# Aggregation matmuls of the fast path split into 64×64 tiles, with a new PSUM layout and one four-dimensional evacuation per feature chunk

A Trainium2 kernel in raw Bass, reviewed for correctness before it was run.

## The reference

~~~python
import numpy as np
import jax
import jax.numpy as jnp
def _softmax(x, axis=-1):
    return jax.nn.softmax(x, axis=axis)
def _gelu(x):
    return jax.nn.gelu(x, approximate=True)
def _silu(x):
    return jax.nn.silu(x)
def _sigmoid(x):
    return jax.nn.sigmoid(x)
def _layernorm(x, axis=-1, eps=1e-05):
    m = jnp.mean(x, axis=axis, keepdims=True)
    v = jnp.var(x, axis=axis, keepdims=True)
    return (x - m) / jnp.sqrt(v + eps)
def _scatter_add(tgt, idx, src, axis=0):
    return tgt.at[idx].add(src)
def _segment_sum(src, seg, n):
    return jax.ops.segment_sum(src, seg, n)
kernel_name = 'mk_adj_resnorm_d1_adj_r2_e5d22d'
def setup_inputs(seed: int=0):
    np.random.seed(seed)
    _w = jnp.asarray
    def _rec_inputs():
        import jax
        import jax.numpy as jnp
        _gk = jax.random.key(seed)
        x = 0.0002141 + 1 * jax.random.normal(jax.random.fold_in(_gk, 1), (128, 64, 384), jnp.float32)
        _a = jax.random.bernoulli(jax.random.fold_in(_gk, 2), 0.125, (128, 64, 64))
        _a = jnp.logical_or(_a, jnp.swapaxes(_a, -1, -2))
        _a = jnp.logical_or(_a, jnp.eye(64, dtype=bool))
        adj = _a.astype(jnp.int32)
        return (x, adj)
    x, adj = _rec_inputs()
    def _L0_gnn_setup():
        import jax, jax.numpy as jnp
        import numpy as np
        B, S, HID, DEP, DS, NTYPES = (8, 128, 384, 64, 384, 45)
        NEG = -1000000000.0
        key = jax.random.key(seed)
        ks = jax.random.split(key, 10)
        sc = lambda fan_in: 1.0 / np.sqrt(fan_in)
        return {'h': jax.random.normal(ks[0], (B, S, HID), dtype=jnp.float32), 'dep_type_matrix': jax.random.randint(ks[1], (B, S, S), 0, NTYPES), 'dep_emb_table': jax.random.normal(ks[2], (NTYPES, DEP), dtype=jnp.float32), 'W1_w': jax.random.normal(ks[3], (HID + DEP, DS), dtype=jnp.float32) * sc(HID + DEP), 'W1_b': jnp.zeros((DS,), dtype=jnp.float32), 'W2_w': jax.random.normal(ks[4], (HID + DEP, DS), dtype=jnp.float32) * sc(HID + DEP), 'W2_b': jnp.zeros((DS,), dtype=jnp.float32), 'gcn_w': jax.random.normal(ks[5], (HID, HID), dtype=jnp.float32) * sc(HID), 'gcn_b': jnp.zeros((HID,), dtype=jnp.float32), 'Wo_w': jax.random.normal(ks[6], (DS, HID), dtype=jnp.float32) * sc(DS), 'Wo_b': jnp.zeros((HID,), dtype=jnp.float32)}
    _L0_gnn_all = _L0_gnn_setup()
    _L0_gnn_in = {k: v for k, v in _L0_gnn_all.items() if k in ('dep_emb_table', 'W1_w', 'W1_b', 'W2_w', 'W2_b', 'gcn_w', 'gcn_b', 'Wo_w', 'Wo_b')}
    del _L0_gnn_all
    return {'x': x, 'adj': adj, 'L0_gnn_dep_emb_table': _L0_gnn_in['dep_emb_table'], 'L0_gnn_W1_w': _L0_gnn_in['W1_w'], 'L0_gnn_W1_b': _L0_gnn_in['W1_b'], 'L0_gnn_W2_w': _L0_gnn_in['W2_w'], 'L0_gnn_W2_b': _L0_gnn_in['W2_b'], 'L0_gnn_gcn_w': _L0_gnn_in['gcn_w'], 'L0_gnn_gcn_b': _L0_gnn_in['gcn_b'], 'L0_gnn_Wo_w': _L0_gnn_in['Wo_w'], 'L0_gnn_Wo_b': _L0_gnn_in['Wo_b']}
def reference(x, adj, L0_gnn_dep_emb_table, L0_gnn_W1_w, L0_gnn_W1_b, L0_gnn_W2_w, L0_gnn_W2_b, L0_gnn_gcn_w, L0_gnn_gcn_b, L0_gnn_Wo_w, L0_gnn_Wo_b):
    import jax
    import jax.numpy as jnp
    def _L0_gnn_ref(h, dep_type_matrix, dep_emb_table, W1_w, W1_b, W2_w, W2_b, gcn_w, gcn_b, Wo_w, Wo_b):
        import jax, jax.numpy as jnp
        import numpy as np
        B, S, HID, DEP, DS, NTYPES = (8, 128, 384, 64, 384, 45)
        NEG = -1000000000.0
        adj = dep_type_matrix != 0
        dep_emb = dep_emb_table[dep_type_matrix]
        hi_t = jnp.einsum('bid,de->bie', h, W1_w[:HID])[:, :, None, :] + jnp.einsum('bijd,de->bije', dep_emb, W1_w[HID:]) + W1_b
        hj_t = jnp.einsum('bjd,de->bje', h, W2_w[:HID])[:, None, :, :] + jnp.einsum('bijd,de->bije', dep_emb, W2_w[HID:]) + W2_b
        relevance = jnp.sum(hi_t * hj_t, axis=-1)
        masked = jnp.where(adj, relevance, NEG)
        A = jax.nn.softmax(masked, axis=2)
        h_syn = h
        for _ in range(1):
            aggregated = jnp.einsum('bij,bjd->bid', A, h_syn)
            h_syn = jax.nn.relu(aggregated @ gcn_w + gcn_b)
        return h_syn @ Wo_w + Wo_b
    x = _layernorm(x + _L0_gnn_ref(x, adj, L0_gnn_dep_emb_table, L0_gnn_W1_w, L0_gnn_W1_b, L0_gnn_W2_w, L0_gnn_W2_b, L0_gnn_gcn_w, L0_gnn_gcn_b, L0_gnn_Wo_w, L0_gnn_Wo_b), axis=-1)
    return x
_drawn_inputs = setup_inputs
def setup_inputs(seed=0):
    import zlib
    import numpy as np
    out = dict(_drawn_inputs(seed))
    spreads = {'L0_gnn_W1_b': (0.0, 0.1),
     'L0_gnn_W2_b': (0.0, 0.1),
     'L0_gnn_gcn_b': (0.0, 0.1),
     'L0_gnn_Wo_b': (0.0, 0.1)}
    factors = {}
    for name, (base, spread) in spreads.items():
        noise = np.random.default_rng([zlib.crc32(name.encode()), seed]).standard_normal(out[name].shape)
        drawn = base * np.exp(spread * noise) if base else spread * noise
        out[name] = jnp.asarray(drawn.astype(out[name].dtype))
    for name, factor in factors.items():
        out[name] = (out[name] * factor).astype(out[name].dtype)
    return out
~~~

## The kernel before

This version passed the check below.

Parts that the change does not touch are left out, as marked.

~~~python
from contextlib import ExitStack
import concourse.bass as bass
from concourse import mybir
F32 = mybir.dt.float32
F32R = mybir.dt.float32r
I32 = mybir.dt.int32
ALU = mybir.AluOpType
ACT = mybir.ActivationFunctionType
AX_X = mybir.AxisListType.X
AX_XY = mybir.AxisListType.XY
P = 128
NEG = 1.0e9
EPS = 1e-5
WARM_UP = 3
def gnn_layernorm_kernel(nc, x, x_t, adj, adj_t, edge, biases, w1_t, w2_t, gcn_w, wo_w, wo_b, out):
    HID, TOKENS = x_t.shape
    NODES = adj.shape[2]
    EDIM, NTYPES = edge.shape[0], edge.shape[1] - 2 * HID
    C = HID // P
    PAIRS = 4
    GT = PAIRS * P
    GROUPS = TOKENS // GT
    HALVES = PAIRS // 2
    HW = HID + 2
    assert 2 * NODES == P and GROUPS % 2 == 0 and GROUPS >= 4
    x_rows = x.rearrange("b n d -> (b n) d").rearrange("(g q p) d -> g p q d", q=PAIRS, p=P)
    out_rows = out.rearrange("b n d -> (b n) d").rearrange("(g q p) d -> g p q d", q=PAIRS, p=P)
    xt_cols = x_t.rearrange("(c p) (g t) -> g p c t", p=P, t=GT)
    adj_rows = adj.rearrange("b i j -> (b i) j").rearrange("(g q p) j -> g p q j", q=PAIRS, p=P)
    x_pair = x.rearrange("b n d -> (b n) d").rearrange("(m p) d -> m p d", p=P)
    out_pair = out.rearrange("b n d -> (b n) d").rearrange("(m p) d -> m p d", p=P)
    xt_pair = x_t.rearrange("(c p) (m t) -> m p c t", p=P, t=P)
    adj_pair = adj.rearrange("b i j -> (b i) j").rearrange("(m p) j -> m p j", p=P)
    adjt_pair = adj_t.rearrange("b j i -> (b j) i").rearrange("(m p) i -> m p i", p=P)
    with ExitStack() as ctx:
        def sb(name, shape, dt=F32):
            return ctx.enter_context(nc.sbuf_tensor(name, shape, dt))
        def sem(name):
            return ctx.enter_context(nc.semaphore(name))
        ident = sb("ident", [P, P])
        w1t_sb = sb("w1t_sb", [P, C, HID])
        w2t_sb = sb("w2t_sb", [P, C, HID + 1])
        edge_sb = sb("edge_sb", [EDIM, NTYPES + 2 * HID])
        emb_sb = edge_sb[:, 0:NTYPES]
        w1e_sb = edge_sb[:, NTYPES:NTYPES + HID]
        w2e_sb = edge_sb[:, NTYPES + HID:NTYPES + 2 * HID]
        bias_sb = sb("bias_sb", [P, 3 * C])
        b1_sb, b2_sb, gb_sb = (bias_sb[:, n * C:(n + 1) * C] for n in range(3))
        wob_sb = sb("wob_sb", [P, HID])
        gcn_sb = sb("gcn_sb", [P, C, HID])
        wo_sb = sb("wo_sb", [P, C, HID])
        c1_sb = sb("c1_sb", [P, C])
        c2_sb = sb("c2_sb", [P, C])
        r_sb = sb("r_sb", [P, C])
        k_sb = sb("k_sb", [P, 1])
        m_hi = sb("m_hi", [P, C, HID], F32R)
        m_lo = sb("m_lo", [P, C, HID], F32R)
        gcn_hi = sb("gcn_hi", [P, C, HW], F32R)
        gcn_lo = sb("gcn_lo", [P, C, HW], F32R)
        wo_hi = sb("wo_hi", [P, C, HID], F32R)
        wo_lo = sb("wo_lo", [P, C, HID], F32R)
        xt_sb = sb("xt_sb", [P, 2, C, GT])
        xt_hi = sb("xt_hi", [P, 2, C, GT], F32R)
        xt_lo = sb("xt_lo", [P, 2, C, GT], F32R)
        x_sb = sb("x_sb", [P, 2, PAIRS, HID])
        adj_sb = sb("adj_sb", [P, 2, PAIRS, NODES], I32)
        neg_sb = sb("neg_sb", [P, 2, PAIRS, NODES])
        gt_sb = sb("gt_sb", [P, C, GT])
        hg_sb = sb("hg_sb", [P, 2, PAIRS, HID + 1])
        srow = sb("srow", [P, PAIRS])
        rel = sb("rel", [P, PAIRS, NODES])
        nmax = sb("nmax", [P, PAIRS])
        prob = sb("prob", [P, PAIRS, NODES])
        psum_row = sb("psum_row", [P, PAIRS])
        rsum = sb("rsum", [P, PAIRS])
        attn = sb("attn", [P, PAIRS, P])
        at_sb = sb("at_sb", [P, GT])
        hs_sb = sb("hs_sb", [P, C, GT])
        hs_hi = sb("hs_hi", [P, C, GT], F32R)
        hs_lo = sb("hs_lo", [P, C, GT], F32R)
        y_sb = sb("y_sb", [P, 2, PAIRS, HID])
        stats = sb("stats", [P, PAIRS, 6])
        mv = sb("mv", [P, PAIRS, 2])
        veps = sb("veps", [P, PAIRS])
        mhalf = sb("mhalf", [P, PAIRS])
        eps_sb = sb("eps_sb", [P, PAIRS])
        rstd = sb("rstd", [P, PAIRS])
        nmr = sb("nmr", [P, PAIRS])
        adj_max = sb("adj_max", [P, PAIRS, NODES], I32)
        row_max = sb("row_max", [P, 1])
        all_max = sb("all_max", [1, 1])
        general = sb("general", [1, 1], I32)
        kinds = sb("kinds", [P, NTYPES], I32)
        ones = sb("ones", [P, 1])
        c1_all = sb("c1_all", [P, C, NTYPES])
        c2_all = sb("c2_all", [P, C, NTYPES])
        c12_all = sb("c12_all", [P, C, NTYPES])
        u_all = sb("u_all", [P, C, NTYPES])
        r_all = sb("r_all", [P, C, NTYPES])
        k_all = sb("k_all", [P, NTYPES])
        xu_sb = sb("xu_sb", [P, NTYPES])
        xr_sb = sb("xr_sb", [P, NTYPES])
        onehot = sb("onehot", [P, NODES, NTYPES])
        pick_u = sb("pick_u", [P, NODES])
        pick_r = sb("pick_r", [P, P])
        edges = sb("edges", [P, NODES])
        bank = [ctx.enter_context(nc.psum_tensor(f"bank{i}", [P, 512], F32)) for i in range(8)]
        PROJ_BANK = bank[0:3]
        VALUE_BANK = [bank[0], bank[1], bank[3], bank[2]]
        OUT_BANK = bank[3:7]
        MIX_BANK = bank[4:7]
        score = bank[7]
        M_BANK = bank[4:7]
        C_BANK = bank[2], bank[7]
        edge_loaded = sem("edge_loaded")
        bias_loaded = sem("bias_loaded")
        w12_loaded = [sem(f"w12_loaded{c}") for c in range(C)]
        gcn_loaded = sem("gcn_loaded")
        wob_loaded = sem("wob_loaded")
        wo_loaded = sem("wo_loaded")
        xt0_loaded = sem("xt0_loaded")
        xt_loaded = [sem(f"xt_loaded{i}") for i in range(2)]
        x_loaded = [sem(f"x_loaded{i}") for i in range(2)]
        adj_loaded = [sem(f"adj_loaded{i}") for i in range(2)]
        stored = [sem(f"stored{i}") for i in range(2)]
        max_zero = sem("max_zero")
        adjmax = sem("adjmax")
        rowmax_ready = sem("rowmax_ready")
        rowmax_mm = sem("rowmax_mm")
        allmax_ready = sem("allmax_ready")
        general_ready = sem("general_ready")
        ident_zero = sem("ident_zero")
        ident_ready = sem("ident_ready")
        attn_zero = sem("attn_zero")
        c2_zero = sem("c2_zero")
        c2_mm = sem("c2_mm")
        c1_mm = sem("c1_mm")
        c2_ready = sem("c2_ready")
        c1_ready = sem("c1_ready")
        xt0_hi = sem("xt0_hi")
        xt0_lo = sem("xt0_lo")
        m_mm = sem("m_mm")
        m_hi_ready = sem("m_hi_ready")
        m_lo_ready = sem("m_lo_ready")
# ... lines 145 to 164 left out
        at_ready = sem("at_ready")
        mix_mm = sem("mix_mm")
        hsr = sem("hsr")
        hshi = sem("hshi")
        hslo = sem("hslo")
        hslo1 = sem("hslo1")
        out_mm = sem("out_mm")
        added = sem("added")
        statd = sem("statd")
        aggrd = sem("aggrd")
# ... lines 175 to 208 left out
        def is_general(eng):
            eng.wait_ge(general_ready, 1)
            return eng.value_load(general[0:1, 0:1], min_val=0, max_val=1) > 0
        def f32(ap):
            return ap.bitcast(F32)
        def run(eng, body):
            body(0, 0, True, False)
            with eng.Fori(0, (GROUPS - 2) // 2) as i:
                body(2 * i + 1, 1, False, False)
                body(2 * i + 2, 0, False, False)
            body(GROUPS - 1, 1, False, True)
        def half(g, slot):
            return g // 2 if isinstance(g, int) else (g - slot) // 2
        STORES = [HALVES * (GROUPS // 2), HALVES * (GROUPS // 2 - 1) + PAIRS]
        block = ctx.enter_context(nc.Block())
        @block.sync
        def _(sp):
# ... lines 226 to 228 left out
            for c in range(C):
                sp.dma_start(w2t_sb[:, c, 0:HID], w2_t[c * P:(c + 1) * P]).then_inc(w12_loaded[c], 16)
                sp.dma_start(w1t_sb[:, c], w1_t[c * P:(c + 1) * P]).then_inc(w12_loaded[c], 16)
            sp.dma_start(xt_sb[:, 0, :, 0:GT // 2], xt_cols[0][:, :, 0:GT // 2]).then_inc(xt0_loaded, 16)
            sp.dma_start(gcn_sb[:], gcn_w.rearrange("(c p) n -> p c n", p=P)).then_inc(gcn_loaded, 16)
            sp.dma_start(xt_sb[:, 0, :, GT // 2:GT], xt_cols[0][:, :, GT // 2:GT]).then_inc(xt_loaded[0], 16)
            sp.dma_start(adj_sb[:, 0], adj_rows[0]).then_inc(adj_loaded[0], 16)
            sp.dma_start(xt_sb[:, 1], xt_cols[1]).then_inc(xt_loaded[1], 16)
# ... lines 237 to 240 left out
            def store(g, slot, h):
                qs = slice(2 * h, 2 * h + 2)
                sp.wait_ge(y_ready, HALVES * g + h + 1)
                sp.dma_start(out_rows[g][:, qs], y_sb[:, slot, qs]).then_inc(stored[slot], 16)
            sp.dma_start(x_sb[:, 1], x_rows[1]).then_inc(x_loaded[1], 16)
            with sp.Fori(0, (GROUPS - 2) // 2) as i:
                for par in (1, 0):
# ... lines 248 to 253 left out
                    sp.dma_start(adj_sb[:, 1 - par], adj_rows[g + 1]).then_inc(adj_loaded[1 - par], 16)
                    sp.wait_ge(added, PAIRS * g)
                    sp.dma_start(x_sb[:, 1 - par], x_rows[g + 1]).then_inc(x_loaded[1 - par], 16)
                    for h in range(HALVES):
                        store(g - 1, 1 - par, h)
            for h in range(HALVES):
                sp.wait_ge(y_end, h + 1)
                qs = slice(2 * h, 2 * h + 2)
                sp.dma_start(out_rows[GROUPS - 2][:, qs], y_sb[:, 0, qs]).then_inc(stored[0], 16)
            for q in range(PAIRS):
                if q < 2:
                    sp.wait_ge(y_end, HALVES + q + 1)
                else:
                    sp.wait_ge(y_ready, HALVES * (GROUPS - 2) + q - 1)
                sp.dma_start(out_rows[GROUPS - 1][:, q], y_sb[:, 1, q]).then_inc(stored[1], 16)
# ... lines 269 to 283 left out
        def _(pe):
            def three(acc, a_hi, a_lo, b_hi, b_lo, first, last):
                pe.matmul(acc, a_hi, b_hi, start=first, stop=False)
                pe.matmul(acc, a_hi, b_lo, start=False, stop=False)
                return pe.matmul(acc, a_lo, b_hi, start=False, stop=last)
            def proj(g, par):
                pe.wait_ge(xlo, g + 1)
                for f in range(C):
                    pe.wait_ge(hg_ready, PAIRS if isinstance(g, int) and g == 1 else PAIRS * g + min(f + 1, 2))
                    fs = slice(f * P, (f + 1) * P)
                    for c in range(C):
                        mm = three(PROJ_BANK[f][:, 0:GT], m_hi[:, c, fs], m_lo[:, c, fs],
                                   xt_hi[:, par, c, :], xt_lo[:, par, c, :], c == 0, c == C - 1)
                    mm.then_inc(proj_mm, 1)
            def score_stage(g, par):
                pe.wait_ge(gt_ready, C * (g + 1))
                if not (isinstance(g, int) and g == 0):
                    pe.wait_ge(at_ready, g)
                for q in range(PAIRS):
                    for c in range(C):
                        for h in range(2):
                            ts = slice(q * P + h * NODES, q * P + (h + 1) * NODES)
                            mm = pe.matmul(score[h * NODES:(h + 1) * NODES, ts], gt_sb[:, c, ts],
                                           xt_sb[:, par, c, ts], start=(c == 0), stop=(c == C - 1))
                mm.then_inc(score_mm, 1)
            def value(g, par, q):
                if isinstance(g, int) and g == 0 and q < 2:
                    pe.wait_ge(xt0_lo, 1)
                else:
                    pe.wait_ge(xlo, g + 1)
                if q < 2:
                    if isinstance(g, int) and g == 1:
                        pe.wait_ge(gt_ready, C + q + 1)
                    elif not isinstance(g, int) or g > 0:
                        pe.wait_ge(gt_ready, C * (g - 1) + q + 1)
                elif q == 2 and isinstance(g, int) and g == 1:
                    pe.wait_ge(hg_ready, 3)
                elif q == 3:
                    pe.wait_ge(gt_ready, C * (g + 1))
                ts = slice(q * P, (q + 1) * P)
                for c in range(C):
                    mm = three(VALUE_BANK[q][:, 0:HW], xt_hi[:, par, c, ts], xt_lo[:, par, c, ts],
                               gcn_hi[:, c, :], gcn_lo[:, c, :], c == 0, c == C - 1)
                mm.then_inc(value_mm, 1)
            def turn(g):
                pe.wait_ge(normed, 2 * (g + 1))
                for q in range(PAIRS):
                    mm = pe.transpose(score[:, q * P:(q + 1) * P], attn[:, q, :], ident[:])
                mm.then_inc(turn_mm, 1)
            def mix(g, par):
                pe.wait_ge(at_ready, g + 1)
                pe.wait_ge(hg_ready, PAIRS * (g + 1))
                for f in range(C):
                    if not (isinstance(g, int) and g == 0):
                        pe.wait_ge(added, PAIRS * (g - 1) + f + 2)
                    for q in range(PAIRS):
                        ts = slice(q * P, (q + 1) * P)
                        mm = pe.matmul(MIX_BANK[f][:, ts], hg_sb[:, par, q, f * P:(f + 1) * P], at_sb[:, ts],
                                       start=True, stop=True)
                    mm.then_inc(mix_mm, 1)
            def out_chunk(g, q, c):
                if c == 0:
                    if q > 0:
                        pe.wait_ge(hsr, C * g + q)
                    elif not (isinstance(g, int) and g == GROUPS - 1):
                        pe.wait_ge(hg_ready, PAIRS * (g + 1) + 3)
                ts = slice(q * P, (q + 1) * P)
                acc = OUT_BANK[q][:, 0:HID]
                pe.wait_ge(hshi, C * g + c + 1)
                pe.matmul(acc, hs_hi[:, c, ts], wo_hi[:, c, :], start=(c == 0), stop=False)
                pe.matmul(acc, hs_hi[:, c, ts], wo_lo[:, c, :], start=False, stop=False)
                if c == 1:
                    pe.wait_ge(hslo1, g + 1)
                else:
                    pe.wait_ge(hslo, 2 * g + (1 if c == 0 else 2))
                mm = pe.matmul(acc, hs_lo[:, c, ts], wo_hi[:, c, :], start=False, stop=(c == C - 1))
                if c == C - 1:
                    mm.then_inc(out_mm, 1)
            def c_stage(n, w, done):
                for c in range(C):
                    mm = pe.matmul(C_BANK[n][:, c:c + 1], w[:, c * P:(c + 1) * P], emb_sb[:, 1:2],
                                   start=True, stop=True)
                mm.then_inc(done, 1)
            pe.wait_ge(attn_zero, 1)
            for _ in range(WARM_UP):
                pe.matmul(OUT_BANK[0][:, 0:HID], attn[:, 0, :], attn[:, 0:C, :].rearrange("p q n -> p (q n)"),
                          start=True, stop=True)
            pe.wait_ge(c2_zero, 1)
            for c in range(C):
                pe.wait_ge(w12_loaded[c], 32)
                for d in range(C):
                    mm = pe.matmul(M_BANK[d][:, 0:HID + 1], w1t_sb[:, c, d * P:(d + 1) * P], w2t_sb[:, c, :],
                                   start=(c == 0), stop=(c == C - 1))
                    if c == 0 and d == 0:
                        pe.wait_ge(edge_loaded, 16)
                        c_stage(1, w2e_sb, c2_mm)
                    if c == C - 1:
                        mm.then_inc(m_mm, 1)
                if c == 0:
                    pe.wait_ge(c2_ready, 1)
# ... lines 384 to 395 left out
            for c in range(C):
                mm = pe.matmul(score[:, C:C + 1], c1_sb[:, c:c + 1].to_broadcast([P, P]),
                               c2_sb[:, c:c + 1], start=(c == 0), stop=(c == C - 1))
            mm.then_inc(rk_mm, 1)
            pe.wait_ge(m_lo_ready, C)
            proj(0, 0)
            value(0, 0, 2)
            value(0, 0, 3)
            def body(g, par, first, last):
                score_stage(g, par)
                if first:
                    proj(1, 1)
                    pe.wait_ge(ident_ready, 1)
                    pe.wait_ge(wo_lo_ready, 1)
                else:
                    for q in range(PAIRS):
                        for c in range(C):
                            out_chunk(g - 1, q, c)
                    if not last:
                        value(g + 1, 1 - par, 0)
                turn(g)
                if first:
                    value(1, 1, 0)
                elif not last:
                    value(g + 1, 1 - par, 1)
                mix(g, par)
                if first:
                    value(1, 1, 1)
                elif not last:
                    proj(g + 1, 1 - par)
                if not last:
                    value(g + 1, 1 - par, 2)
                    value(g + 1, 1 - par, 3)
# ... lines 429 to 437 left out
            with pe.If(is_general(pe)):
                for slot in range(2):
                    pe.wait_ge(stored[slot], 1 + 16 * STORES[slot])
                for n, w in enumerate((w1e_sb, w2e_sb)):
                    for c in range(C):
                        mm = pe.matmul(bank[n][:, c * NTYPES:(c + 1) * NTYPES], w[:, c * P:(c + 1) * P], emb_sb,
                                       start=True, stop=True)
                mm.then_inc(c_all_mm, 1)
                pe.wait_ge(c_all_ready, 1)
                pe.wait_ge(c12_ready, 1)
                for n, (w, c_all) in enumerate(((w1t_sb, c2_all), (w2t_sb, c1_all))):
                    for f in range(C):
                        for c in range(C):
                            pe.matmul(bank[2 + n][:, f * NTYPES:(f + 1) * NTYPES], w[:, c, f * P:(f + 1) * P],
                                      c_all[:, c, :], start=(c == 0), stop=(c == C - 1))
                for c in range(C):
                    mm = pe.matmul(bank[4][:, 0:NTYPES], ones[:].to_broadcast([P, P]), c12_all[:, c, :],
                                   start=(c == 0), stop=(c == C - 1))
                mm.then_inc(tables_mm, 1)
                pe.wait_ge(tables_ready, 1)
                with pe.Fori(0, TOKENS // P) as n:
                    pe.wait_ge(pair_xt_loaded, 16 * (n + 1))
                    for f in range(C):
                        for c in range(C):
                            for part in (m_hi, m_lo):
                                pe.matmul(bank[0][:, f * P:(f + 1) * P], f32(part[:, c, f * P:(f + 1) * P]),
                                          xt_sb[:, 0, c, 0:P], start=(c == 0 and part is m_hi),
                                          stop=(c == C - 1 and part is m_lo))
                    for acc, table in ((bank[1][:, 0:HID], gcn_sb), (bank[2][:, 0:NTYPES], u_all),
                                       (bank[3][:, 0:NTYPES], r_all)):
                        for c in range(C):
                            mm = pe.matmul(acc, xt_sb[:, 0, c, 0:P], table[:, c, :],
                                           start=(c == 0), stop=(c == C - 1))
                    mm.then_inc(pair_x_mm, 1)
                    pe.wait_ge(pair_x_ready, n + 1)
                    for c in range(C):
                        pe.matmul(score[:, 0:P], gt_sb[:, c, 0:P], xt_sb[:, 0, c, 0:P], start=(c == 0), stop=False)
                    pe.wait_ge(pair_pick, 6 * n + 3)
                    pe.matmul(score[:, 0:P], pick_r[:], ident[:], start=False, stop=True).then_inc(pair_score_mm, 1)
                    pe.wait_ge(pair_attn, n + 1)
                    pe.transpose(score[:, P:2 * P], attn[:, 0, :], ident[:]).then_inc(pair_turn_mm, 1)
                    pe.wait_ge(pair_at_ready, n + 1)
                    for f in range(C):
                        mm = pe.matmul(bank[4][:, f * P:(f + 1) * P], hg_sb[:, 0, 0, f * P:(f + 1) * P],
                                       at_sb[:, 0:P], start=True, stop=True)
                    mm.then_inc(pair_mix_mm, 1)
                    pe.wait_ge(pair_hs_ready, n + 1)
                    for c in range(C):
                        mm = pe.matmul(bank[5][:, 0:HID], hs_sb[:, c, 0:P], wo_sb[:, c, :],
                                       start=(c == 0), stop=(c == C - 1))
                    mm.then_inc(pair_out_mm, 1)
        @block.scalar
        def _(act):
            act.dma_start(bias_sb[:], biases).then_inc(bias_loaded, 16)
            def split_x(g, slot):
                act.wait_ge(xt_loaded[slot], 16 * (half(g, slot) + 1))
                act.copy(xt_hi[:, slot], xt_sb[:, slot]).then_inc(xhi, 1)
            def project_out(g, chunks=range(C)):
                for f in chunks:
                    act.wait_ge(proj_mm, C * g + f + 1)
                    act.activation(gt_sb[:, f, :], PROJ_BANK[f][:, 0:GT], ACT.Identity,
                                   bias=r_sb[:, f:f + 1]).then_inc(gt_ready, 1)
            def normalise(g, slot, part, pairs):
                act.wait_ge(nmr_ready, part + 1)
                for q in pairs:
                    a = act.activation(y_sb[:, slot, q, :], y_sb[:, slot, q, :], ACT.Identity,
                                       bias=nmr[:, q:q + 1], scale=rstd[:, q:q + 1])
                a.then_inc(y_end, 1)
            act.wait_ge(xt0_loaded, 16)
            act.copy(xt_hi[:, 0, :, 0:GT // 2], xt_sb[:, 0, :, 0:GT // 2]).then_inc(xt0_hi, 1)
            act.wait_ge(gcn_loaded, 16)
            act.copy(gcn_hi[:, :, 0:HID], gcn_sb[:]).then_inc(gcn_hi_ready, 1)
            act.wait_ge(xt_loaded[0], 16)
            act.copy(xt_hi[:, 0, :, GT // 2:GT], xt_sb[:, 0, :, GT // 2:GT]).then_inc(xhi, 1)
            for d in range(C):
                act.wait_ge(m_mm, d + 1)
                act.copy(gcn_hi[:, d, HID:HW],
                         M_BANK[d][:, HID:HID + 1].to_broadcast([P, 2])).then_inc(gcn_hi_ready, 1)
            for d in range(C):
                act.wait_ge(gcn_lo_ready, d + 2)
                act.copy(m_hi[:, d, :], M_BANK[d][:, 0:HID]).then_inc(m_hi_ready, 1)
            split_x(1, 1)
            act.wait_ge(wo_loaded, 16)
            act.copy(wo_hi[:], wo_sb[:]).then_inc(wo_hi_ready, 1)
            act.wait_ge(rk_ready, 1)
            act.wait_ge(bias_loaded, 16)
            project_out(0)
            def body(g, par, first, last):
                if not first and not last:
                    split_x(g + 1, 1 - par)
                if first:
                    project_out(1, (0,))
                act.wait_ge(masked, 3 * (g + 1))
                for q in range(PAIRS):
                    a = act.activation(prob[:, q, :], rel[:, q, :], ACT.Exp, bias=nmax[:, q:q + 1],
                                       accum_out=psum_row[:, q:q + 1])
                a.then_inc(expd, 1)
                if first:
                    project_out(1, (1, 2))
                act.wait_ge(turn_mm, g + 1)
                act.copy(at_sb[:], score[:, 0:GT]).then_inc(at_ready, 1)
                for f in range(C):
                    act.wait_ge(mix_mm, C * g + f + 1)
                    act.activation(hs_sb[:, f, :], MIX_BANK[f][:, 0:GT], ACT.Relu,
                                   bias=gb_sb[:, f:f + 1]).then_inc(hsr, 1)
                if last:
                    normalise(g - 1, 0, 0, (0, 1))
                    normalise(g - 1, 0, 1, (2, 3))
                elif not first:
                    project_out(g + 1)
            run(act, body)
            for q in (0, 1):
                normalise(GROUPS - 1, 1, HALVES + q, (q,))
            with act.If(is_general(act)):
                with act.Fori(0, TOKENS // P) as n:
                    act.wait_ge(pair_rel, 5 * (n + 1))
                    act.activation(prob[:, 0, :], rel[:, 0, :], ACT.Exp, bias=nmax[:, 0:1],
                                   accum_out=psum_row[:, 0:1]).then_inc(pair_exp, 1)
                    act.wait_ge(pair_turn_mm, n + 1)
                    act.copy(at_sb[:, 0:P], score[:, P:2 * P]).then_inc(pair_at_ready, 1)
                    act.wait_ge(pair_mix_mm, n + 1)
                    for f in range(C):
                        a = act.activation(hs_sb[:, f, 0:P], bank[4][:, f * P:(f + 1) * P], ACT.Relu,
                                           bias=gb_sb[:, f:f + 1])
                    a.then_inc(pair_hs_ready, 1)
        @block.vector
        def _(dve):
            def value_out(g, slot, q):
                dve.wait_ge(value_mm, PAIRS * g + q + 1)
                dve.tensor_copy(hg_sb[:, slot, q, :], VALUE_BANK[q][:, 0:HID + 1]).then_inc(hg_ready, 1)
            def add_x(g, slot, q):
                if q == 0:
                    dve.wait_ge(xb, g + 1)
                    dve.wait_ge(stored[slot], 1 + 16 * HALVES * half(g, slot))
                dve.wait_ge(out_mm, PAIRS * g + q + 1)
                dve.tensor_tensor(y_sb[:, slot, q, :], OUT_BANK[q][:, 0:HID], x_sb[:, slot, q, :],
                                  ALU.add).then_inc(added, 1)
            def statistics(g, slot, q):
                dve.wait_ge(added, PAIRS * g + q + 1)
                dve.bn_stats(stats[:, q, :], y_sb[:, slot, q, :]).then_inc(statd, 1)
            def residual(g, slot, q):
# ... lines 579 to 590 left out
            dve.memset(w2t_sb[:, 0, HID:HID + 1], 0.0).then_inc(c2_zero, 1)
            dve.memset(attn[:], 0.0).then_inc(attn_zero, 1)
            dve.memset(adj_max[:], 0).then_inc(max_zero, 1)
            dve.wait_ge(bias_loaded, 16)
            dve.wait_ge(c2_mm, 1)
            dve.tensor_tensor(c2_sb[:], C_BANK[1][:, 0:C], b2_sb, ALU.add)
            dve.tensor_tensor(w2t_sb[:, 1:C, HID], C_BANK[1][:, 1:C], b2_sb[:, 1:C], ALU.add).then_inc(c2_ready, 1)
            halves = [slice(0, GT // 2), slice(GT // 2, GT)]
            dve.wait_ge(xt0_hi, 1)
            dve.tensor_tensor(xt_lo[:, 0, :, halves[0]], xt_sb[:, 0, :, halves[0]], f32(xt_hi[:, 0, :, halves[0]]),
                              ALU.subtract).then_inc(xt0_lo, 1)
            dve.wait_ge(gcn_hi_ready, 1)
# ... lines 603 to 610 left out
            dve.wait_ge(xhi, 1)
            dve.tensor_tensor(xt_lo[:, 0, :, halves[1]], xt_sb[:, 0, :, halves[1]], f32(xt_hi[:, 0, :, halves[1]]),
                              ALU.subtract).then_inc(xlo, 1)
            for d in range(C):
# ... lines 615 to 626 left out
            def body(g, par, first, last):
                dve.wait_ge(hg_ready, PAIRS * (g + 1))
                dve.tensor_scalar(srow[:], hg_sb[:, par, :, HID], k_sb[:, 0:1], None, ALU.add).then_inc(srow_ready, 1)
                dve.wait_ge(score_mm, g + 1)
                dve.wait_ge(negm, g + 1)
                dve.wait_ge(srow_ready, g + 1)
                if not first:
                    dve.wait_ge(expd, g)
                for q in range(PAIRS):
                    for h in range(2):
                        ps = slice(h * NODES, (h + 1) * NODES)
                        a = dve.scalar_tensor_tensor(
                            rel[ps, q, :], score[ps, q * P + h * NODES:q * P + (h + 1) * NODES],
                            srow[ps, q:q + 1], adj_sb[ps, par, q, :], ALU.add, ALU.mult)
                a.then_inc(masked, 1)
                dve.wait_ge(masked, 3 * g + 1)
                dve.tensor_tensor(rel[:], rel[:], neg_sb[:, par], ALU.add).then_inc(masked, 1)
                dve.wait_ge(masked, 3 * g + 2)
                dve.tensor_reduce(nmax[:], rel[:], AX_X, ALU.max, negate=True).then_inc(masked, 1)
                if not first:
                    residual(g - 1, 1 - par, 0)
                if first:
                    dve.wait_ge(max_zero, 1)
                else:
                    dve.wait_ge(adjmax, g)
                dve.tensor_tensor(adj_max[:], adj_max[:], adj_sb[:, par], ALU.max).then_inc(adjmax, 1)
# ... lines 653 to 655 left out
                if first:
                    dve.wait_ge(attn_zero, 1)
                for h in range(2):
                    ps = slice(h * NODES, (h + 1) * NODES)
                    a = dve.tensor_tensor(attn[ps, :, h * NODES:(h + 1) * NODES], prob[ps],
                                          rsum[ps, :].rearrange("p (q o) -> p q o", o=1)
                                          .to_broadcast([NODES, PAIRS, NODES]), ALU.mult)
                a.then_inc(normed, 1)
                if not first:
                    residual(g - 1, 1 - par, 1)
                    dve.wait_ge(statd, PAIRS * (g - 1) + 2)
# ... lines 667 to 670 left out
                if first:
                    value_out(1, 1, 0)
                elif not last:
                    value_out(g + 1, 1 - par, 0)
                    moments((2, 3))
                    normalise(g - 1, 1 - par, 1, (0, 1))
                    value_out(g + 1, 1 - par, 1)
                    normalise(g - 1, 1 - par, 2, (2, 3))
                else:
                    moments((2, 3))
                for f in range(C):
                    dve.wait_ge(hsr, C * g + f + 1)
                    dve.tensor_copy(hs_hi[:, f, :], hs_sb[:, f, :]).then_inc(hshi, 1)
                    if (f != 1) if last else (f == 1):
                        dve.wait_ge(hshi, C * g + f + 1)
                        dve.tensor_tensor(hs_lo[:, f, :], hs_sb[:, f, :], f32(hs_hi[:, f, :]),
                                          ALU.subtract).then_inc(hslo if last else hslo1, 1)
                if first:
                    value_out(1, 1, 1)
                if not last:
                    value_out(g + 1, 1 - par, 2)
                    value_out(g + 1, 1 - par, 3)
# ... lines 693 to 713 left out
            with dve.If(is_general(dve)):
# ... lines 715 to 717 left out
                for n, (c_all, b_sb) in enumerate(((c1_all, b1_sb), (c2_all, b2_sb))):
                    for c in range(C):
                        a = dve.tensor_scalar(c_all[:, c, :], bank[n][:, c * NTYPES:(c + 1) * NTYPES],
                                              b_sb[:, c:c + 1], None, ALU.add)
                a.then_inc(c_all_ready, 1)
# ... lines 723 to 725 left out
                for c in range(C):
                    dve.tensor_copy(u_all[:, c, :], bank[2][:, c * NTYPES:(c + 1) * NTYPES])
                    dve.tensor_copy(r_all[:, c, :], bank[3][:, c * NTYPES:(c + 1) * NTYPES])
                dve.tensor_copy(k_all[:], bank[4][:, 0:NTYPES]).then_inc(tables_ready, 1)
                dve.wait_ge(tables_ready, 1)
                dve.wait_ge(zero_ready, 1)
# ... lines 732 to 734 left out
                with dve.Fori(0, TOKENS // P) as n:
# ... lines 736 to 739 left out
                    dve.tensor_copy(xr_sb[:], bank[3][:, 0:NTYPES])
                    dve.tensor_tensor(xu_sb[:], bank[2][:, 0:NTYPES], k_all[:], ALU.add).then_inc(pair_x_ready, 1)
                    dve.wait_ge(pair_adj_loaded, 32 * (n + 1))
                    for side, row in ((1, xr_sb), (0, xu_sb)):
# ... lines 744 to 772 left out
                    dve.wait_ge(pair_rel, 5 * n + 4)
                    dve.tensor_reduce(nmax[:, 0:1], rel[:, 0, :], AX_X, ALU.max, negate=True).then_inc(pair_rel, 1)
                    dve.wait_ge(pair_exp, n + 1)
                    dve.reciprocal(rsum[:, 0:1], psum_row[:, 0:1]).then_inc(pair_rsum, 1)
# ... lines 777 to 797 left out
        def _(pool):
# ... lines 799 to 837 left out
            def body(g, par, first, last):
# ... lines 839 to 848 left out
                for f in ((1,) if last else (0, 2)):
                    pool.wait_ge(hshi, C * g + f + 1)
                    pool.tensor_tensor(hs_lo[:, f, :], hs_sb[:, f, :], f32(hs_hi[:, f, :]),
                                       ALU.subtract).then_inc(hslo1 if last else hslo, 1)
            run(pool, body)
            pool.wait_ge(y_end, HALVES)
# ... lines 855 to 864 left out
def kernel(x, adj, L0_gnn_dep_emb_table, L0_gnn_W1_w, L0_gnn_W1_b, L0_gnn_W2_w, L0_gnn_W2_b,
# ... lines 866 to 889 left out
    for name, a in laid_out.items():
        a = np.ascontiguousarray(a)
        arrays[f"in_{name}_dram"] = a
        args.append(nc.dram_tensor(f"in_{name}_dram", a.shape, mybir.dt.from_np(a.dtype), kind="ExternalInput").ap())
    out = nc.dram_tensor("out_0_dram", x.shape, F32, kind="ExternalOutput").ap()
# ... lines 895 to 898 left out
~~~

## The change

The attention matrix of a pair of graphs is block diagonal, so half of each 128×128 aggregation product multiplies zeros. The change computes only the diagonal 64×64 blocks and runs the two graphs of a pair as separate row-tile streams into different PSUM banks, so that their matmuls can overlap. PSUM becomes one eight-bank tensor. ScalarE then gathers both graphs of a feature chunk in one Relu, reading two banks at once for chunks 0 and 1.

~~~diff
--- before.py
+++ after.py
@@ -21,8 +21,9 @@
     GT = PAIRS * P
     GROUPS = TOKENS // GT
     HALVES = PAIRS // 2
     HW = HID + 2
+    MIX = PAIRS * NODES
     assert 2 * NODES == P and GROUPS % 2 == 0 and GROUPS >= 4
     x_rows = x.rearrange("b n d -> (b n) d").rearrange("(g q p) d -> g p q d", q=PAIRS, p=P)
     out_rows = out.rearrange("b n d -> (b n) d").rearrange("(g q p) d -> g p q d", q=PAIRS, p=P)
     xt_cols = x_t.rearrange("(c p) (g t) -> g p c t", p=P, t=GT)
@@ -103,13 +104,14 @@
         onehot = sb("onehot", [P, NODES, NTYPES])
         pick_u = sb("pick_u", [P, NODES])
         pick_r = sb("pick_r", [P, P])
         edges = sb("edges", [P, NODES])
-        bank = [ctx.enter_context(nc.psum_tensor(f"bank{i}", [P, 512], F32)) for i in range(8)]
+        banks = ctx.enter_context(nc.psum_tensor("banks", [P, 8, 512], F32))
+        bank = [banks[:, i, :] for i in range(8)]
         PROJ_BANK = bank[0:3]
         VALUE_BANK = [bank[0], bank[1], bank[3], bank[2]]
         OUT_BANK = bank[3:7]
-        MIX_BANK = bank[4:7]
+        EVEN_BANK, LAST_BANK, ODD_BANK = 4, 5, 6
         score = bank[7]
         M_BANK = bank[4:7]
         C_BANK = bank[2], bank[7]
         edge_loaded = sem("edge_loaded")
@@ -332,16 +334,27 @@
                 mm.then_inc(turn_mm, 1)
             def mix(g, par):
                 pe.wait_ge(at_ready, g + 1)
                 pe.wait_ge(hg_ready, PAIRS * (g + 1))
-                for f in range(C):
-                    if not (isinstance(g, int) and g == 0):
-                        pe.wait_ge(added, PAIRS * (g - 1) + f + 2)
+                def pass_of(*streams):
                     for q in range(PAIRS):
-                        ts = slice(q * P, (q + 1) * P)
-                        mm = pe.matmul(MIX_BANK[f][:, ts], hg_sb[:, par, q, f * P:(f + 1) * P], at_sb[:, ts],
-                                       start=True, stop=True)
-                    mm.then_inc(mix_mm, 1)
+                        for f, h, b, at in streams:
+                            rows = slice(h * NODES, (h + 1) * NODES)
+                            for e in range(2):
+                                mm = pe.matmul(
+                                    bank[b][e * NODES:(e + 1) * NODES, at + q * NODES:at + (q + 1) * NODES],
+                                    hg_sb[rows, par, q, f * P + e * NODES:f * P + (e + 1) * NODES],
+                                    at_sb[rows, q * P + h * NODES:q * P + (h + 1) * NODES], start=True, stop=True)
+                    return mm
+                if not (isinstance(g, int) and g == 0):
+                    pe.wait_ge(added, PAIRS * (g - 1) + 3)
+                pe.wait_ge(attn_zero, 1)
+                pass_of((0, 0, EVEN_BANK, 0), (2, 1, LAST_BANK, MIX))
+                if not (isinstance(g, int) and g == 0):
+                    pe.wait_ge(added, PAIRS * g)
+                    pe.wait_ge(attn_zero, 1)
+                pass_of((1, 0, EVEN_BANK, MIX), (0, 1, ODD_BANK, 0))
+                pass_of((2, 0, LAST_BANK, 0), (1, 1, ODD_BANK, MIX)).then_inc(mix_mm, 1)
             def out_chunk(g, q, c):
                 if c == 0:
                     if q > 0:
                         pe.wait_ge(hsr, C * g + q)
@@ -496,8 +509,14 @@
                 for f in chunks:
                     act.wait_ge(proj_mm, C * g + f + 1)
                     act.activation(gt_sb[:, f, :], PROJ_BANK[f][:, 0:GT], ACT.Identity,
                                    bias=r_sb[:, f:f + 1]).then_inc(gt_ready, 1)
+            def mixed(f):
+                if f == 2:
+                    halves = banks[:, LAST_BANK, :].rearrange("p (h m) -> p h m", h=2)
+                else:
+                    halves = banks[:, EVEN_BANK:ODD_BANK + 1:ODD_BANK - EVEN_BANK, f * MIX:(f + 1) * MIX]
+                return halves.rearrange("p h (q n) -> p h q n", n=NODES)
             def normalise(g, slot, part, pairs):
                 act.wait_ge(nmr_ready, part + 1)
                 for q in pairs:
                     a = act.activation(y_sb[:, slot, q, :], y_sb[:, slot, q, :], ACT.Identity,
@@ -535,12 +554,12 @@
                 if first:
                     project_out(1, (1, 2))
                 act.wait_ge(turn_mm, g + 1)
                 act.copy(at_sb[:], score[:, 0:GT]).then_inc(at_ready, 1)
+                act.wait_ge(mix_mm, g + 1)
                 for f in range(C):
-                    act.wait_ge(mix_mm, C * g + f + 1)
-                    act.activation(hs_sb[:, f, :], MIX_BANK[f][:, 0:GT], ACT.Relu,
-                                   bias=gb_sb[:, f:f + 1]).then_inc(hsr, 1)
+                    act.activation(hs_sb[:, f, :].rearrange("p (q h n) -> p h q n", h=2, n=NODES), mixed(f),
+                                   ACT.Relu, bias=gb_sb[:, f:f + 1]).then_inc(hsr, 1)
                 if last:
                     normalise(g - 1, 0, 0, (0, 1))
                     normalise(g - 1, 0, 1, (2, 3))
                 elif not first:
~~~

## The check

The check is the build for the chip, then a run in the instruction-level simulator with its race detector on. The run must end, and the outputs must be finite and agree with the reference within bounds. The ways it can end:

A. it passes
B. a data race: two accesses to the same memory (SBUF, PSUM or DRAM) that nothing orders, a PSUM bank conflict among them
C. a semaphore race: a wait that different increments can meet, or an increment or clear that is not ordered with a wait and can change what the wait sees
D. deadlock or hang: instructions wait on each other for ever, whether the build finds the cycle, the simulator stops, or the run times out
E. NaN or inf turns up in an output or on the way
F. wrong values: finite, but they differ from the reference by more than the check allows
G. a read of memory that was never written or still holds another tile's data, or an access out of bounds
H. the build refuses the kernel: no space, an operand or instruction that the hardware rules do not allow, or a check of the builder such as low-precision accumulation
I. the chip stops the program with an error

## The review, before the run

**Layout.** `MIX` is 256. Bank 4 holds (f0,h0) at column 0 and (f1,h0) at column 256. Bank 5 holds (f2,h0) and (f2,h1). Bank 6 holds (f0,h1) and (f1,h1). `mixed(f)` takes `4:7:2` for f<2 and the two halves of bank 5 for f=2, so h comes out in the right order. The output view `p (q h n) -> p h q n` puts a token at q·128+h·64+n, matching `at_sb`. Both shapes are [128,2,4,64]. The dropped blocks of `attn` are the zeros of its memset, so the values are unchanged.

**Tiles.** Operands start at partition 0 or 64 and outputs at 0 or 64, which are legal positions. Each pass sends h=0 and h=1 to different banks. Bank 5 gets h1 in pass one and h0 in pass three, with pass two between them. Every product is a single `start=True, stop=True`, so clearing a bank's bits loses no sum.

**ScalarE read over two banks.** The free pattern has three dimensions, the bank step is 1024 fp32 elements, and operands are fp32. A build refusal looks unlikely.

**Entry to banks 4–6.** DVE's `add_x` reads `OUT_BANK[q]`, which is bank 3+q. Pass one writes banks 4 and 5 after `added` ≥ 4(g−1)+3, which covers q=1 and q=2. Pass two adds bank 6 after `added` ≥ 4g. Both are right. `moments((2,3))` needs the q=2 and q=3 residuals before DVE waits on `hsr`, so no cycle appears.

**Counts.** `mix_mm` now rises once per group and ScalarE waits for g+1. `hsr` still rises three times. `attn_zero` rises once, so its extra waits are harmless. `at_sb` is rewritten only after ScalarE has passed the previous `mix_mm`. An `hg_sb` slot is reused only after DVE has waited on that group's `hsr`.

**Exit from banks 4–6, the place deserving least trust.** `out_chunk` still has `if q > 0: pe.wait_ge(hsr, C * g + q)`. That matched the old layout, where bank 3+q was freed by Relu number q. The new readers are:
- Bank 4 (q=1): Relu f=0 and f=1, so `hsr` must reach 3g+2. The code waits for 3g+1.
- Bank 5 (q=2): Relu f=2, so it must reach 3g+3. The code waits for 3g+2.
- Bank 6 (q=3): Relu f=0 and f=1. The wait for 3g+3 is sufficient.

In the steady body the loops are q outer, c inner. There `out_chunk(g-1, 0, 2)` waits for all three `hshi` increments, and DVE makes the last of those after all three `hsr` increments. That closes the hole transitively.

The last group is issued after `run(pe, body)`, in lines not shown. A q-outer order would make the `q > 0` wait redundant and the separate `c` parameter pointless. Their presence points to c outer, so that chunk 0 of every pair runs while later chunks are still being evacuated.

In that order PE at (q=1,c=0) has seen only `hsr` 3g+1, `hshi` 3g+1 and `hslo` 2g+1. None follows Relu f=1. PE writes bank 4 columns 0–383 while ScalarE may read its columns 256–511. At (q=2,c=0) PE writes bank 5 with Relu f=2 unordered.

The Trainium skill's PSUM page says two engines on the same bank and quadrant collide even at disjoint columns. Here the columns overlap too. Simulated timing may keep the values right, but the race detector needs an ordering edge.

If the tail is in fact q outer, the change looks sound. Remaining risks are the wide PSUM tensor, the strided bank slice, and an unseen wait on the old `mix_mm` count.

Chances: A 29%, B 57%, C 2%, D 3%, E 1%, F 2%, G 1%, H 4%, I 1%.

Forecast: B

## The result

The version failed with a data race.

~~~text
PsumBankConflict: PSUM bank conflict (core 0): PE WRITE(banks) and the earlier PE WRITE(banks) both use PSUM bank 5, partitions 0-31, and nothing orders them: the earlier instruction is PE instruction #175 and engine PE is only synchronized with PE instructions through #151. PSUM collision: two Tensor Engine matmuls from different row tiles (stationary operands at SBUF partitions 64 and 0, tiling mode 64x64) write the same PSUM bank quadrant (partitions 0-63 and 0-63) without ordering. The PE array runs different row tiles of one tiling mode concurrently; on trn2 this is NRT error 1004 (PSUM_COLLISION) at 4 or more fp32 columns per matmul and silently wrong sums at 1-2 columns. Order the two with a semaphore wait, or put them on different banks. (neuron-cc's scheduler fences such pairs, in a pass concourse does not run; Tile serializes the accesses to each PSUM bank.)
Prior Instruction I-439 :  PE Matmult out=[dt.float32@banks_set+3008:[[4096, 64], [1, 64]]] in=[dt.float32@at_sb_set+33216:[[512, 64], [1, 64]], dt.float32@hg_sb_set+198531:[[3080, 64], [1, 64]]] start_tensor_calc=True stop_tensor_calc=True tile_size=(64, 64) tile_position=(64, 0) 
Current Instruction I-457 :  PE Matmult out=[dt.float32@banks_set+2560:[[4096, 64], [1, 64]]] in=[dt.float32@at_sb_set:[[512, 64], [1, 64]], dt.float32@hg_sb_set+256:[[3080, 64], [1, 64]]] start_tensor_calc=True stop_tensor_calc=True tile_size=(64, 64) tile_position=(0, 0) 
~~~

## The repair

A later version passed the same check. Against the failing version:

~~~diff
--- before.py
+++ after.py
@@ -104,19 +104,19 @@
         onehot = sb("onehot", [P, NODES, NTYPES])
         pick_u = sb("pick_u", [P, NODES])
         pick_r = sb("pick_r", [P, P])
         edges = sb("edges", [P, NODES])
         banks = ctx.enter_context(nc.psum_tensor("banks", [P, 8, 512], F32))
         bank = [banks[:, i, :] for i in range(8)]
         PROJ_BANK = bank[0:3]
         VALUE_BANK = [bank[0], bank[1], bank[3], bank[2]]
         OUT_BANK = bank[3:7]
-        EVEN_BANK, LAST_BANK, ODD_BANK = 4, 5, 6
+        MIX_BANK = ((4, 4, 5), (6, 6, 7))
         score = bank[7]
         M_BANK = bank[4:7]
         C_BANK = bank[2], bank[7]
         edge_loaded = sem("edge_loaded")
         bias_loaded = sem("bias_loaded")
         w12_loaded = [sem(f"w12_loaded{c}") for c in range(C)]
         gcn_loaded = sem("gcn_loaded")
         wob_loaded = sem("wob_loaded")
         wo_loaded = sem("wo_loaded")
@@ -159,18 +159,19 @@
         score_mm = sem("score_mm")
         value_mm = sem("value_mm")
         hg_ready = sem("hg_ready")
         srow_ready = sem("srow_ready")
         masked = sem("masked")
         expd = sem("expd")
         normed = sem("normed")
         turn_mm = sem("turn_mm")
         at_ready = sem("at_ready")
+        mix_begun = sem("mix_begun")
         mix_mm = sem("mix_mm")
         hsr = sem("hsr")
         hshi = sem("hshi")
         hslo = sem("hslo")
         hslo1 = sem("hslo1")
         out_mm = sem("out_mm")
         added = sem("added")
         statd = sem("statd")
         aggrd = sem("aggrd")
@@ -294,19 +295,19 @@
                     pe.wait_ge(hg_ready, PAIRS if isinstance(g, int) and g == 1 else PAIRS * g + min(f + 1, 2))
                     fs = slice(f * P, (f + 1) * P)
                     for c in range(C):
                         mm = three(PROJ_BANK[f][:, 0:GT], m_hi[:, c, fs], m_lo[:, c, fs],
                                    xt_hi[:, par, c, :], xt_lo[:, par, c, :], c == 0, c == C - 1)
                     mm.then_inc(proj_mm, 1)
             def score_stage(g, par):
                 pe.wait_ge(gt_ready, C * (g + 1))
                 if not (isinstance(g, int) and g == 0):
-                    pe.wait_ge(at_ready, g)
+                    pe.wait_ge(hsr, C * g)
                 for q in range(PAIRS):
                     for c in range(C):
                         for h in range(2):
                             ts = slice(q * P + h * NODES, q * P + (h + 1) * NODES)
                             mm = pe.matmul(score[h * NODES:(h + 1) * NODES, ts], gt_sb[:, c, ts],
                                            xt_sb[:, par, c, ts], start=(c == 0), stop=(c == C - 1))
                 mm.then_inc(score_mm, 1)
             def value(g, par, q):
                 if isinstance(g, int) and g == 0 and q < 2:
@@ -331,39 +332,40 @@
                 pe.wait_ge(normed, 2 * (g + 1))
                 for q in range(PAIRS):
                     mm = pe.transpose(score[:, q * P:(q + 1) * P], attn[:, q, :], ident[:])
                 mm.then_inc(turn_mm, 1)
             def mix(g, par):
                 pe.wait_ge(at_ready, g + 1)
                 pe.wait_ge(hg_ready, PAIRS * (g + 1))
                 def pass_of(*streams):
                     for q in range(PAIRS):
-                        for f, h, b, at in streams:
+                        for f, h in streams:
+                            at = MIX * (f % 2)
                             rows = slice(h * NODES, (h + 1) * NODES)
                             for e in range(2):
                                 mm = pe.matmul(
-                                    bank[b][e * NODES:(e + 1) * NODES, at + q * NODES:at + (q + 1) * NODES],
+                                    bank[MIX_BANK[h][f]][e * NODES:(e + 1) * NODES, at + q * NODES:at + (q + 1) * NODES],
                                     hg_sb[rows, par, q, f * P + e * NODES:f * P + (e + 1) * NODES],
                                     at_sb[rows, q * P + h * NODES:q * P + (h + 1) * NODES], start=True, stop=True)
                     return mm
                 if not (isinstance(g, int) and g == 0):
                     pe.wait_ge(added, PAIRS * (g - 1) + 3)
-                pe.wait_ge(attn_zero, 1)
-                pass_of((0, 0, EVEN_BANK, 0), (2, 1, LAST_BANK, MIX))
+                pe.sem_inc(mix_begun, 1)
+                pass_of((0, 0), (2, 1))
                 if not (isinstance(g, int) and g == 0):
                     pe.wait_ge(added, PAIRS * g)
-                    pe.wait_ge(attn_zero, 1)
-                pass_of((1, 0, EVEN_BANK, MIX), (0, 1, ODD_BANK, 0))
-                pass_of((2, 0, LAST_BANK, 0), (1, 1, ODD_BANK, MIX)).then_inc(mix_mm, 1)
+                    pe.sem_inc(mix_begun, 1)
+                pass_of((1, 0), (0, 1))
+                pass_of((2, 0), (1, 1)).then_inc(mix_mm, 1)
             def out_chunk(g, q, c):
                 if c == 0:
                     if q > 0:
-                        pe.wait_ge(hsr, C * g + q)
+                        pe.wait_ge(hsr, C * g + (0, 2, 3, 2)[q])
                     elif not (isinstance(g, int) and g == GROUPS - 1):
                         pe.wait_ge(hg_ready, PAIRS * (g + 1) + 3)
                 ts = slice(q * P, (q + 1) * P)
                 acc = OUT_BANK[q][:, 0:HID]
                 pe.wait_ge(hshi, C * g + c + 1)
                 pe.matmul(acc, hs_hi[:, c, ts], wo_hi[:, c, :], start=(c == 0), stop=False)
                 pe.matmul(acc, hs_hi[:, c, ts], wo_lo[:, c, :], start=False, stop=False)
                 if c == 1:
                     pe.wait_ge(hslo1, g + 1)
@@ -505,22 +507,20 @@
             def split_x(g, slot):
                 act.wait_ge(xt_loaded[slot], 16 * (half(g, slot) + 1))
                 act.copy(xt_hi[:, slot], xt_sb[:, slot]).then_inc(xhi, 1)
             def project_out(g, chunks=range(C)):
                 for f in chunks:
                     act.wait_ge(proj_mm, C * g + f + 1)
                     act.activation(gt_sb[:, f, :], PROJ_BANK[f][:, 0:GT], ACT.Identity,
                                    bias=r_sb[:, f:f + 1]).then_inc(gt_ready, 1)
             def mixed(f):
-                if f == 2:
-                    halves = banks[:, LAST_BANK, :].rearrange("p (h m) -> p h m", h=2)
-                else:
-                    halves = banks[:, EVEN_BANK:ODD_BANK + 1:ODD_BANK - EVEN_BANK, f * MIX:(f + 1) * MIX]
+                at, b = MIX * (f % 2), MIX_BANK[0][f]
+                halves = banks[:, b:b + 3:2, at:at + MIX]
                 return halves.rearrange("p h (q n) -> p h q n", n=NODES)
             def normalise(g, slot, part, pairs):
                 act.wait_ge(nmr_ready, part + 1)
                 for q in pairs:
                     a = act.activation(y_sb[:, slot, q, :], y_sb[:, slot, q, :], ACT.Identity,
                                        bias=nmr[:, q:q + 1], scale=rstd[:, q:q + 1])
                 a.then_inc(y_end, 1)
             act.wait_ge(xt0_loaded, 16)
             act.copy(xt_hi[:, 0, :, 0:GT // 2], xt_sb[:, 0, :, 0:GT // 2]).then_inc(xt0_hi, 1)
~~~

## Which parts matter

Each of these was run through the same check:

- only the part of the repair at lines 168 to 168 (from `mix_mm = sem("mix_mm")`) of the failing version: failed with a data race, as before
- only the part of the repair at lines 303 to 340 (from `pe.wait_ge(at_ready, g)`) of the failing version: was refused by the build ("ValueError: too many values to unpack (expected 2) /   line 217, in run: body(0, 0, True, False) /   line 435, in body: mix(g, par)")
- the repair without its part at lines 303 to 340 (from `pe.wait_ge(at_ready, g)`) of the failing version: was refused by the build ("ValueError: not enough values to unpack (expected 4, got 2) /   line 218, in run: body(0, 0, True, False) /   line 435, in body: mix(g, par)")

## Why

The fault is in the bank assignment inside `mix`. `EVEN_BANK, LAST_BANK, ODD_BANK = 4, 5, 6` gives bank 4 only h=0 streams and bank 6 only h=1 streams. Bank 5 receives both: `(2, 1, LAST_BANK, MIX)` in pass one and `(2, 0, LAST_BANK, 0)` in pass three. The value of h picks `rows`, the operands' start partition, and so the row tile of the PE array: 0 or 64.

The two printed instructions decode exactly.
- I-439 writes `banks_set+3008`. Bank 5 starts at 5·512 = 2560, and 3008 − 2560 = 448 = 256 + 3·64. That is pass one, f=2, h=1, q=3, e=0, with `tile_position=(64, 0)`.
- I-457 writes `banks_set+2560`, column 0 of bank 5. That is pass three, f=2, h=0, q=0, e=0, with `tile_position=(0, 0)`.

After I-439 come the e=1 partner and pass two's 4·2·2 = 16 matmuls, which puts the first matmul of pass three 18 later. The numbers agree.

The trip is g=0. The operand `hg_sb_set+256` is slot 0. By the next slot-0 group, the two earlier mixes (2·48), three score stages (3·24) and three projections (3·27) already make 249 PE instructions, more than #175.

"Only synchronized with PE instructions through #151" also follows. `value(1, 1, 0)` issues nine matmuls (#152–#160) between `turn(0)` and `mix(0)`. Pass one then starts at #161, and its fifteenth matmul is #175. So #151 is the last transpose, which PE learns has finished through `turn_mm` and then `at_ready`. For g=0 the remaining waits in `mix`, on `hg_ready` and `attn_zero`, stand before pass one, and none stands between pass one and pass three. The intervening pass is work, not synchronization. For g>0 the waits before pass two are on DVE's `added` for the previous group and on `attn_zero`, a memset done once. Neither follows pass one.

The curing lines are `MIX_BANK = ((4, 4, 5), (6, 6, 7))`, the indexing `bank[MIX_BANK[h][f]]`, and the matching `mixed(f)`. Within `mix`, row tile 0 now writes only banks 4 and 5, and row tile 64 only banks 6 and 7, so the two share no bank. That is the tool's second suggestion ("or put them on different banks"). It removes the conflict rather than hiding it.

Bank 7 is `score`, which explains `pe.wait_ge(hsr, C * g)` in `score_stage`. The Relu of f=2 now reads bank 7, and the old `at_ready` wait did not cover that read. This line supports the new layout and is not the cure for the old conflict.

`(0, 2, 3, 2)[q]` in `out_chunk` corrects when banks 4 to 6 are free of Relu reads. It concerns PE against ScalarE, which the message does not mention. `mix_begun` has no waiter in the printed code. Declaring it alone failed as before.

The other two part runs isolate nothing. They split the change of stream tuples from four fields to two, and the build refused both on unpacking. So no run separates the bank move from the `hsr` changes. Whether the old `out_chunk` wait would have raced as well stays open, because the tail's order is not printed. The purpose of `mix_begun` is not shown either.

## On a chip

It could do harm: the Trainium skill's PSUM page says two TensorE writes from different row tiles of one tiling mode into one bank and quadrant raise error 1004 at four or more fp32 columns, and these matmuls write 64. Nothing shown measures whether two such matmuls with 17 others between them would really be in flight together, so harm on every run is not established.

## The review in hindsight

The letter was right, but the fault was not the one named. The review wrote "Bank 5 gets h1 in pass one and h0 in pass three, with pass two between them" and filed it as safe. That sentence contains the whole conflict. It rested on pass two standing between the two writers, and it named no wait that orders them.

The code shows there is none. For g=0 the guarded waits in `mix` drop out, and in no group does a PE wait between pass one and pass three depend on pass one. The review also checked that each pass sends h=0 and h=1 to different banks, but that holds within a pass, and across the three it let the shared bank 5 stand. A table of row tile against bank over all six streams shows bank 5 alone with both.

Its forecast rested on `pe.wait_ge(hsr, C * g + q)`. The thresholds it derived (2, 3 and a sufficient third) fit the repair's `(0, 2, 3, 2)[q]`. No run above shows that place racing, and the reported stop comes in the first group's `mix`, before any `out_chunk`. The forecast was therefore correct through a separate suspicion that remains unproven.

## What to carry to other kernels

When a matmul is split into row tiles, list every stream's operand start partition against its PSUM bank and quadrant, over the whole sequence and not just within one pass. Two row tiles of one tiling mode in one bank and quadrant need a semaphore wait that follows the first write, or an explicit drain between the two; other matmuls in between on the same engine do not count as order. Giving each row tile its own banks removes this conflict between row tiles, but the waits of the old users of any bank taken over must then be checked again.
